# ConvNeXt-style block, then a windowed selective scan in four directions

A Trainium2 kernel in raw Bass, and a series of changes to it. Each change is traced through the code, then its result is given.

`layer0` runs a 7x7 depthwise convolution, normalisation, an MLP and a mixing step over row strips, and leaves its results in `act_d` and `base_d`. `layer1` walks over tiles of `TW` = 8 windows of 64 pixels, and each tile takes `STEPS1` = 48 scan steps over two orientations f, two directions h, six channel groups J and two halves s. In each step Activation writes decays into a slot of `state`, TensorE writes the inputs into one of two `dbu` tiles in PSUM, VectorE scans, GpSimd multiplies by `cc`, and TensorE sums the states into `yb`. The windows lie in `state` in a permuted order, which `decays`, `inputs`, `c_out` and `sum_states` all have to follow. Semaphore counts order all engines and DMAs, and each compute engine runs its own loop over tiles and steps with projections and normalisations of neighbouring tiles placed between the steps.

## The inputs

The reference program's inputs, by name, type and shape:

~~~text
x: float32 [32, 96, 56, 56]
L0_conv_conv_w: float32 [96, 1, 7, 7]
L0_conv_conv_b: float32 [96]
L0_conv_ln_g: float32 [96]
L0_conv_ln_b: float32 [96]
L0_conv_w1: float32 [96, 384]
L0_conv_b1: float32 [384]
L0_conv_w2: float32 [384, 96]
L0_conv_b2: float32 [96]
L0_conv_layer_scale: float32 [96, 1, 1]
L1_conv_gamma: float32 [96]
L1_conv_beta: float32 [96]
L1_conv_alpha: float32 []
L1_conv_ln1_g: float32 [96]
L1_conv_ln1_b: float32 [96]
L1_conv_in_proj_w: float32 [96, 384]
L1_conv_conv_w: float32 [192, 1, 3, 3]
L1_conv_conv_b: float32 [192]
L1_conv_x_proj_w: float32 [4, 38, 192]
L1_conv_dt_w: float32 [4, 192, 6]
L1_conv_dt_b: float32 [4, 192]
L1_conv_A_logs: float32 [768, 16]
L1_conv_Ds: float32 [768]
L1_conv_outnorm_g: float32 [192]
L1_conv_outnorm_b: float32 [192]
L1_conv_out_proj_w: float32 [192, 96]
~~~

## The kernel

This version passes the check below. Parts that the changes do not touch are left out, as marked.

~~~python
from contextlib import ExitStack
import concourse.bass as bass
from concourse import mybir
F32 = mybir.dt.float32
F32R = mybir.dt.float32r
ALU = mybir.AluOpType
ACT = mybir.ActivationFunctionType
C = 96
H = W = 56
PIX = H * W
ROWS = 8
RT = ROWS * W
NR = H // ROWS
STEPS = 2 * NR
HID = 4 * C
HC3 = HID // 128
TAPS = 7
HALF = TAPS // 2
PROWS = HALF + 1
PLOW = [0, TAPS - 1]
PCOLS = TAPS + len(PLOW)
XROWS = H + HALF
CS = 8
WPX = CS * CS
NWX = W // CS
WPI = (H // CS) * NWX
TW = 8
TOK = TW * WPX
DN = 2 * C
NS = 16
RK = 6
JB = 64
NJ = DN // JB
JC = 32
NJC = DN // JC
NG = 128 // JC
MG = NS // NG
WPS = TW // 2
STEP = WPS * MG * WPX
TQ = 64
NE = WPX // TQ
PHASE_J = [0, 1, 0, 1, 2, 3, 2, 3, 4, 5, 4, 5]
PHASE_H = [0, 0, 1, 1] * 3
LAST_STEP = [18, 22]
UPP = len(PHASE_J)
SPP = 2 * UPP
UNITS = 2 * UPP
STEPS1 = 2 * SPP
INPUTS = 2 * NE * NG
LNEPS = 1e-5
ROOT_RESET = 2.0 ** 45
A_LEAST = 1e-20
SP_B, SP_P = 5 / 6, 0.6
SP_SHIFT = 2.0 ** -21
SP_LEAST = 2.0 ** -80
NSLOT = 6
SCRATCH = 2048
def rev(ap, n):
    return ap[:, n - 1::-1]
def windows(ap):
    return ap.rearrange("p (w i j) -> p w i j", i=CS, j=CS)
def turned(ap):
    return ap.rearrange("p (w i j) -> p w j i", i=CS, j=CS)
def layer0(nc, x, conv_w, conv_b, ln_g, ln_b, w1, b1, w2, b2, layer_scale, gamma, beta, alpha, act_d, base_d):
    NB = x.shape[0]
    ctx = ExitStack()
    with ctx:
        def sb(name, shape, dt=F32):
            return ctx.enter_context(nc.sbuf_tensor(name, shape, dt))
        def ps(name, shape):
            return ctx.enter_context(nc.psum_tensor(name, shape, F32))
        def sem(name):
            return ctx.enter_context(nc.semaphore(name))
# ... lines 74 to 137 left out
        LOADS = (3 * PROWS + 1) * 16
        WLOADS = (3 * PROWS + 3 * HALF * len(PLOW) + 12) * 16
        with nc.Block() as block:
            @block.sync
            def _(sp):
                pixels = x.rearrange("b c h w -> b c (h w)")
                def load(b, par):
                    one = pixels[bass.ds(b, 1)].rearrange("a c f -> (a c) f")
                    for cb in range(3):
                        for s in range(PROWS):
                            top = (HALF - s) * W
                            sp.dma_start(shifted[32 * s:32 * s + 32, par, cb, top:top + PIX],
                                         one[32 * cb:32 * cb + 32, :]).then_inc(img_in[par], 16)
                    sp.dma_start(image[:, par, :], one).then_inc(img_in[par], 16)
                for par in range(2):
                    load(par, par)
                if NB > 2:
                    with sp.Fori(0, NB // 2 - 1, 1) as i:
                        for par in range(2):
                            sp.wait_ge(conv_done, i * STEPS + NR * (par + 1))
                            sp.wait_ge(mixed_done, i * STEPS + NR * (par + 1))
                            load(i * 2 + 2 + par, par)
            @block.gpsimd
# ... lines 161 to 202 left out
            def _(pe):
# ... lines 204 to 225 left out
                def normalise_1(n):
                    pe.wait_ge(h_done, n + 1)
                    nc.tensor.matmul(cen_p[:, 0:RT], center[:], h_sb[:], start=True, stop=True).then_inc(cen_done, 1)
                def normalise_2(n):
                    pe.wait_ge(sq_done, n + 1)
                    nc.tensor.matmul(var_p[:, 0:RT], mean[:], sq[:], start=True, stop=True).then_inc(var_done, 1)
                def conv_ahead(i, s, part, last):
                    if s >= STEPS:
# ... lines 234 to 241 left out
                def body(i, last=False):
                    for s in range(STEPS):
                        n = i * STEPS + s
                        more = not (last and s == STEPS - 1)
                        pe.wait_ge(xn_done, n + 1)
                        for k in range(HC3):
                            nc.tensor.matmul(hid_p[k][:, 0:RT], w1g[:, 128 * k:128 * k + 128], xn[:],
                                             start=True, stop=True).then_inc(up_done, 1)
                        if more:
                            normalise_1(n + 1)
                        conv_ahead(i, s + 2, 0, last)
                        if more:
                            normalise_2(n + 1)
                        conv_ahead(i, s + 2, 1, last)
                        for k in range(HC3):
                            pe.wait_ge(gelu_done, n * HC3 + k + 1)
                            done = nc.tensor.matmul(out_p[:, 0:RT], w2_s[:, k, :], hid[:, k, :],
                                                    start=k == 0, stop=k == HC3 - 1)
                        done.then_inc(down_done, 1)
                        conv_ahead(i, s + 2, 2, last)
# ... lines 262 to 272 left out
            def _(act):
                act.wait_ge(loaded_w, WLOADS)
                act.wait_ge(consts, 10)
                def squares(n):
                    act.wait_ge(cen_done, n + 1)
                    nc.scalar.activation(sq[:], cen_p[:, 0:RT], ACT.Square).then_inc(sq_done, 1)
                def deviation(n):
# ... lines 280 to 282 left out
                    act.wait_ge(lnv_done, n + 1)
                    nc.scalar.activation(rstd[:], lnv[:], ACT.Exp, scale=-0.5).then_inc(rstd_done, 1)
                def hidden(n):
                    for k in range(HC3):
# ... lines 287 to 295 left out
                def finish(i, par):
# ... lines 297 to 299 left out
                    act.wait_ge(ivar_done, b + 1)
                    nc.scalar.activation(istd[:, 1:2], istd[:, 0:1], ACT.Exp, scale=-0.5).then_inc(istd_done, 1)
                    act.wait_ge(scale_done, b + 1)
                    nc.scalar.activation(acted[:, par, :], mixed[:, par, :], ACT.Silu, scale=scale[:, par, 0:1],
                                         bias=scale[:, par, 1:2]).then_inc(acted_done, 1)
                act.wait_ge(w_built, 3)
                act.wait_ge(bias_done, 1)
                def body(i, first=False, last=False):
                    for s in range(STEPS):
                        n = i * STEPS + s
                        hidden(n)
                        if not (last and s == STEPS - 1):
                            squares(n + 1)
                            deviation(n + 1)
                        leave_mlp(n)
                        if s == 0 and not first:
                            finish(i - 1, 1)
                        if s == NR:
                            finish(i, 0)
# ... lines 319 to 327 left out
            def _(dve):
# ... lines 329 to 349 left out
                CUT = 14
                def conv_below(i, s, some):
# ... lines 352 to 356 left out
                    for q in some:
# ... lines 358 to 365 left out
                        if q < 2:
                            if rows < ROWS:
                                nc.vector.memset(whole[:, rows:ROWS, :], 0.0)
                            nc.vector.tensor_scalar(dst, src, weight, None, ALU.mult).then_inc(tap_done, 1)
                        else:
                            dve.wait_ge(tap_done, (i * STEPS + s) * len(dtaps) + q - 1)
                            nc.vector.scalar_tensor_tensor(dst, src, weight, dst, ALU.mult, ALU.add).then_inc(tap_done, 1)
                def add_below(i, s):
                    n = i * STEPS + s
# ... lines 375 to 418 left out
                every = range(len(dtaps))
                def body(i, first=False, last=False):
                    for s in range(STEPS):
                        more = s + 2 < STEPS or not last
                        ahead = (i, s + 2) if s + 2 < STEPS else (i + 1, s + 2 - STEPS)
                        if more:
                            conv_below(*ahead, every[:CUT])
                        if not (last and s == STEPS - 1):
                            normalise(i * STEPS + s + 1)
                        if more:
                            conv_below(*ahead, every[CUT:])
                        if not first and s % NR == 0:
                            dve.wait_ge(stored[s // NR], i * 32)
                        add_image(i, s // NR, s % NR)
                        if more:
                            add_below(*ahead)
                        if s == 0 and not first:
                            finish(i - 1, 1)
                        if s == NR:
                            finish(i, 0)
# ... lines 439 to 449 left out
ROW_ONE, ROW_B, ROW_C = RK, 16, 32
N_WLOADS = 4 + 4 + 3 + 1 + 4 * 2 + 2 * 2 * NJ * 5
N_CONSTS = 31 + 128 // TQ
PARTS = [(2 * JB, 0), (JB, 2 * JB)]
PP = [("cen", 1), ("var", 1), ("s10", 0), ("yf1", -1), ("d02", 0), ("ymean", -1), ("s11", 0), ("d10", 0),
      ("xin0", 1), ("xin1", 1), ("yvar", -1), ("s12", 0), ("d11", 0), ("cv0", 1), ("d12", 0), ("cv1", 1),
      ("xd0", 1), ("xd1", 1), ("s00", 1), ("z0", 1), ("z1", 1), ("yout", -1), ("s01", 1), ("d00", 1),
      ("s02", 1), ("yf0", 0), ("d01", 1)]
S_CEN, S_VAR, S_NORM = 1, 2, 4
S_YF, S_YMEAN, S_TAKEN, S_YSQ, S_YVAR, S_SCALED, S_AFFINE, S_GATED, S_YOUT, S_OUT = (
    {46: (0, 0), 6: (-1, 1)}, 8, 10, 11, 15, 17, [19, 20], 21, 34, 36)
S_XIN, S_CONV, S_SILU, S_XD, S_Z = [13, 14], [21, 26], 27, [28, 29], [32, 33]
CHAINS = [(4, 1, 0), (11, 1, 1), (18, 1, 2), (31, 0, 0), (38, 0, 1), (45, 0, 2)]
DUT = {12: (0, 1, 0), 20: (0, 1, 1), 25: (0, 1, 2), 40: (1, 0, 0), 47: (1, 0, 1), 7: (0, 0, 2)}
L_LOG, L_PROD, L_MIN, L_U = 1, 2, 5, 5
S_BT = {8: 1, 32: 0}
BUILD = {18: (0, 0), 19: (0, 2), 20: (0, 1), 21: (0, 3), 22: (1, 0), 23: (1, 2), 24: (1, 1), 25: (1, 3)}
S_YE = [10, 12, 18, 20, 26, 28]
AHEAD, LAG = 4, 4
def layer1(nc, ln_g, ln_b, in_w, conv_w, conv_b, xproj_w, dt_w, dt_b, A_logs, Ds, on_g, on_b, out_w, alpha,
           act_d, base_d, cd, out, NT):
    ctx = ExitStack()
    with ctx:
        def sb(name, shape, dt=F32):
            return ctx.enter_context(nc.sbuf_tensor(name, shape, dt))
        def ps(name, shape):
            return ctx.enter_context(nc.psum_tensor(name, shape, F32))
        def sem(name):
            return ctx.enter_context(nc.semaphore(name))
# ... lines 479 to 530 left out
        z = sb("z", [128, 2, TOK])
        in_l = state[0:C, 0, 0:2, :].rearrange("p w x -> p (w x)")[:, 0:4 * C]
        dbu = [ps(f"dbu{i}", [128, STEP]) for i in range(2)]
        yb = [ps(f"yb{i}", [128, TOK]) for i in range(2)]
        b_t = ps("b_t", [128, TOK])
        pp = ps("pp", [128, TOK])
        wl, consts, a_exp_done, a_built, wfold, wbias, wbiased = [
            sem(n + "_1") for n in "wl consts a_exp_done a_built wfold wbias wbiased".split()]
        pp_ready, pp_read = sem("pp_ready"), sem("pp_read")
        inputs_due = sem("inputs_due")
        (act_in, ln_done, rs_done, shifts, u_done, z_done) = [
            sem(n + "_1") for n in "act_in ln_done rs_done shifts u_done z_done".split()]
        (sp_exp, sp_ln, sp_act, sp_prod, sp_min, dl_done, hd_done, reset_done) = [
            sem(n + "_1") for n in "sp_exp sp_ln sp_act sp_prod sp_min dl_done hd_done reset_done".split()]
        dl_in = [sem(f"dl_in{j}") for j in range(NJ)]
        cd_in = [sem(f"cd_in{f}") for f in range(2)]
        cc_in = [[sem(f"cc_in{h}{s}") for s in range(2)] for h in range(2)]
        (bt_ready, dg_done, dbu_ready, da_done, scan_done, hc_done, ysum_done, ye_done) = [
            sem(n + "_1") for n in "bt_ready dg_done dbu_ready da_done scan_done hc_done ysum_done ye_done".split()]
        (ysq_done, yln_done, yrs_done, yaff_done, g_done, base_in, stored) = [
            sem(n + "_1") for n in "ysq_done yln_done yrs_done yaff_done g_done base_in stored".split()]
        SHIFTS = 9 * 16
        DUPS = 4 * NG * 16
        CDS = 4 * NG * 16
        CCS = NG * 16
        STORES = TW * 16
        def later(t):
            return not (isinstance(t, int) and t == 0)
        def has(t):
            return 0 <= t < NT if isinstance(t, int) else True
        def uses_before(b, name):
            at = [n for n, _ in PP].index(name)
            ahead = sum(off == 1 for _, off in PP)
# ... lines 564 to 576 left out
        def turned_by(T, f, j):
            name = f"d{f}{j}"
            return uses_before(T - dict(PP)[name], name)
        def unit(p):
            f, of_phase = p // SPP, p % SPP // 2
            return f, PHASE_J[of_phase], PHASE_H[of_phase], p // 2 % NSLOT, p % 2
        def block_of(ap, blk):
            return ap[:, 128 * blk:128 * blk + 128]
        def halves(ap):
            return ap.rearrange("p (k x) -> p k x", k=2)
        def by_place(ap):
            return ap.rearrange("p (k q t) -> p q k t", k=2, t=WPX)
        def chain(T, f, j):
            return T * (2 * NJ) + f * NJ + j
        def chains_at(b, p, lag):
            due = []
            for first, f, j in CHAINS:
                T = b + 1 - f - (first + lag) // STEPS1
# ... lines 595 to 599 left out
        with nc.Block() as block:
            @block.sync
            def _(sp):
                loads = []
                def load(dst, src):
                    loads.append(sp.dma_start(dst, src).then_inc(wl, 16))
                sp.wait_ge(consts, 2)
                load(in_l, in_w)
                load(lng[:, 0:1], ln_g.rearrange("(c a) -> c a", a=1))
# ... lines 609 to 638 left out
                def load_act(T):
                    src = act_d[:, bass.ds(T * TOK, TOK)]
                    sp.dma_start(xa[:], src).then_inc(act_in, 16)
                def load_base(b):
                    T = b - 1
                    if has(b + 1):
                        sp.wait_ge(pp_ready, uses_before(b, "cen") + 1)
                    else:
                        sp.wait_ge(stored, T * STORES)
                    src = base_d[:, bass.ds(T * TOK, TOK)]
                    sp.dma_start(res[:], src).then_inc(base_in, 16)
                def store(b):
                    T = b - 1
                    view = out.rearrange("b c (y i) (x j) -> b y x c i j", i=CS, j=CS)
                    places = []
                    for w in range(TW):
# ... lines 655 to 659 left out
                        else:
                            places.append(view[bass.ds(img, 1), bass.ds(y, 1), bass.ds(xx, 1)].rearrange(
                                "b y x c i j -> (b y x c) i j"))
                    sp.wait_ge(pp_read, uses_before(b, "yout") + 1)
                    for w, dst in enumerate(places):
                        sp.dma_start(dst, res[:, w * WPX:w * WPX + WPX].rearrange("c (i j) -> c i j", j=CS)
                                     ).then_inc(stored, 16)
                def shift_rows(b):
                    sp.wait_ge(pp_read, uses_before(b, "xin1") + 1)
                    for dy in range(3):
                        a, c = max(0, 1 - dy), CS - max(0, dy - 1)
                        for r in range(3):
                            src = xi[32 * r:32 * r + 32, :, :].rearrange("p m (w x) -> p (m w) x", x=WPX)
                            dst = xs[32 * dy:32 * dy + 32, 2 * r:2 * r + 2, :].rearrange("p m (w x) -> p (m w) x", x=WPX)
                            sp.dma_start(dst[:, :, a * CS:c * CS],
                                         src[:, :, (a + dy - 1) * CS:(c + dy - 1) * CS]).then_inc(shifts, 16)
                def both_halves(T, f, j):
                    sp.wait_ge(reset_done, chain(T, f, j) + 1)
                    for h in range(2):
                        for e in range(2):
                            top = JB * h + JC * e
                            for g in range(NG):
                                sp.dma_start(dl[JC * g:JC * g + JC, 2 * j + e, h, :],
                                             dd[top:top + JC, 0, :]).then_inc(dl_in[j], 16)
                def c_out(b, f):
                    sp.wait_ge(pp_read, uses_before(b, f"xd{f}") + 1)
                    for h in range(2):
                        for g in range(NG):
                            top = JB * h + ROW_C + MG * g
                            for k in range(2):
                                sp.dma_start(cd[f, h, g].rearrange("s (v k) m t -> k m (s v) t", k=2)[k],
                                             halves(xd[top:top + MG, f, :])[:, k, :].rearrange("m (q t) -> m q t", t=WPX)
                                             ).then_inc(cd_in[f], 16)
                def c_rows(T, f, h, s):
                    phase = T * 2 + f
                    if h == 0 and s == 0:
                        sp.wait_ge(cd_in[f], T * CDS + CDS)
                    if later(phase):
                        sp.wait_ge(hc_done, phase * SPP + (LAST_STEP[h] + s + 1 - SPP))
                    for g in range(NG):
                        sp.dma_start(cc[JC * g:JC * g + JC, h, s, :],
                                     cd[f, h, g, s].rearrange("w m t -> (w m t)").partition_broadcast(JC)
                                     ).then_inc(cc_in[h][s], 16)
                def body(b):
                    if has(b):
                        c_rows(b, 0, 1, 0)
                        c_rows(b, 0, 1, 1)
                    if has(b - 1):
                        load_base(b)
                    if has(b):
                        both_halves(b, 0, 2)
                        both_halves(b, 1, 0)
                    if has(b + 1):
                        shift_rows(b)
                    if has(b):
                        both_halves(b, 1, 1)
                        c_rows(b, 1, 0, 0)
                        c_rows(b, 1, 0, 1)
                        c_rows(b, 1, 1, 0)
                        both_halves(b, 1, 2)
                        c_rows(b, 1, 1, 1)
                    if has(b + 1):
                        c_out(b, 0)
                    if has(b - 1):
                        store(b)
                    if has(b + 1):
                        both_halves(b + 1, 0, 0)
                    if has(b + 2):
                        if has(b - 1):
                            sp.wait_ge(stored, b * STORES)
                        else:
                            sp.wait_ge(pp_ready, uses_before(b, "cen") + 1)
                        load_act(b + 2)
                    if has(b + 1):
                        c_rows(b + 1, 0, 0, 0)
                        both_halves(b + 1, 0, 1)
                        c_rows(b + 1, 0, 0, 1)
                        c_out(b, 1)
# ... lines 738 to 744 left out
                body(NT)
                sp.wait_ge(stored, NT * STORES)
            @block.gpsimd
            def _(pool):
                def fill_diag(dst, base, pattern, fill=1.0):
                    return nc.gpsimd.affine_select(out=dst, in_=dst, compare_op=ALU.not_equal, fill=fill, base=base,
                                                   pattern=pattern, channel_multiplier=1)
# ... lines 752 to 762 left out
                for h in range(2):
                    fill_diag(pick_b[:, NS * h:NS * h + NS], -(JB * h + ROW_B), [[-1, NS]]).then_inc(consts, 1)
                    n += 1
                for i in range(4):
                    if i:
                        pool.wait_ge(consts, n)
                    fill_diag(mask[:], -JC * i, [[-1, JC]]).then_inc(consts, 1)
                    n += 1
                    if i < WPX * 2 // TQ:
                        fill_diag(mask_q[:], -TQ * i, [[-1, TQ]]).then_inc(consts, 1)
                        n += 1
                    if i < 3:
                        fill_diag(eye3[:], -32 * i, [[-1, 32]]).then_inc(consts, 1)
                        n += 1
                    if i < 2:
                        fill_diag(one_row[:], -(JB * i + ROW_ONE), [[0, 1]]).then_inc(consts, 1)
                        n += 1
                assert n == N_CONSTS
                def times_c(b, p):
# ... lines 782 to 785 left out
                    its = state[:, slot, WPS * s:WPS * s + WPS, :].rearrange("p w x -> p (w x)")
                    nc.gpsimd.tensor_tensor(its, its, cc[:, h, s, :], ALU.mult).then_inc(hc_done, 1)
                def product(T, f, j):
                    pool.wait_ge(sp_act, chain(T, f, j) + 1)
                    nc.gpsimd.tensor_tensor(sp_y[:], sp_y[:], sp_w[:], ALU.mult).then_inc(sp_prod, 1)
                def step_size(T, f, j):
                    c = chain(T, f, j)
                    pool.wait_ge(sp_min, c + 1)
                    if j > 0:
                        pool.wait_ge(dl_in[j - 1], (T * 2 + f + 1) * DUPS)
                    elif later(T * 2 + f):
                        pool.wait_ge(dl_in[NJ - 1], (T * 2 + f) * DUPS)
                    nc.gpsimd.tensor_tensor(dd[:, 0, :], sp_r[:], sp_y[:], ALU.add).then_inc(dl_done, 1)
                def times_u(T, f, j):
# ... lines 800 to 812 left out
                def reset(T, f, j):
                    phase = T * 2 + f
                    pool.wait_ge(hd_done, chain(T, f, j) + 1)
                    if later(phase):
                        pool.wait_ge(da_done, phase * (UPP * MG) + (4 * j + 4 - UPP) * MG)
                    nc.gpsimd.tensor_tensor(dd[:, 0, 0::WPX], resets[:], resets[:], ALU.mult).then_inc(reset_done, 1)
                def gate(T):
                    pool.wait_ge(yaff_done, T * 2 + 2)
                    pool.wait_ge(z_done, T + 1)
                    nc.gpsimd.tensor_tensor(yf[:], yf[:], z[:], ALU.mult).then_inc(g_done, 1)
                def body(b):
                    for p in range(STEPS1):
                        if has(b):
                            times_c(b, p)
                        for T, f, j in chains_at(b, p, L_PROD):
                            product(T, f, j)
                        for T, f, j in chains_at(b, p, L_U):
                            step_size(T, f, j)
                            times_u(T, f, j)
                            reset(T, f, j)
                        if p == S_GATED and has(b - 1):
                            gate(b - 1)
# ... lines 835 to 841 left out
            def _(pe):
# ... lines 843 to 852 left out
                def inputs(T, p, e):
                    f, J, h, _, s = unit(p)
                    phase, j = T * 2 + f, J // 2
                    if e == 0:
                        if not (isinstance(T, int) and T == 0 and p < 2):
                            pe.wait_ge(scan_done, T * STEPS1 + p - 1)
                        if p % SPP // 2 in (0, 2):
                            pe.wait_ge(dg_done, phase * 8 + 4 * h + 2 * s + 2)
                        if p % SPP % 8 == 0:
                            pe.wait_ge(pp_read, turned_by(T, f, j) + 1)
                        pe.sem_inc(inputs_due, 1)
                    for k in range(2):
                        for v in range(2):
                            its = slice(JB * v + TQ * e, JB * v + TQ * e + TQ)
                            for g in range(NG):
                                dst = dbu[p % 2][JC * g:JC * g + JC, TOK * v + 256 * k:TOK * v + 256 * k + 256].rearrange(
                                    "p (m t) -> p m t", t=WPX)
                                col = 128 * (2 * k + s) + JB * h + JC * (J % 2)
                                last = nc.tensor.matmul(dst[:, :, TQ * e:TQ * e + TQ], du_t[its, j, col:col + JC],
                                                        dg[its, h, 2 * k + s, MG * TQ * g:MG * TQ * g + MG * TQ].rearrange(
                                                            "p (m t) -> p m t", t=TQ), start=True, stop=True)
                                if k == 1:
                                    last.then_inc(dbu_ready, 1)
                def first_halves_written(T, p):
                    pe.wait_ge(dbu_ready, (T * STEPS1 + p) * INPUTS + INPUTS // NE)
                def sum_states(T, p):
                    f, J, h, slot, s = unit(p)
                    bank = yb[J % 2]
                    pe.wait_ge(hc_done, T * STEPS1 + p + 1)
                    if s == 0 and h == 0 and (later(T) or 6 * f + J > 1):
                        pe.wait_ge(ye_done, T * (2 * NJC) + 6 * f + J - 1)
                    at = 128 * (1 - s if h else s)
                    for m in range(MG):
                        src = state[:, slot, WPS * s:WPS * s + WPS, m * WPX:m * WPX + WPX].rearrange(
                            "p (v k) t -> p k v t", k=2)
                        dst = halves(bank[JC * m:JC * m + JC, :])[:, :, at:at + 128].rearrange("p k (v t) -> p k v t", t=WPX)
                        last = nc.tensor.matmul(dst, mask[:], src[:, ::-1, ::-1, ::-1] if h else src,
                                                start=h == 0 and s == 0, stop=h == 1 and s == 1)
                    if h == 0 and f == 0:
                        last = nc.tensor.matmul(halves(bank[0:JC, :])[:, :, at:at + 128],
                                                skip_l[:, J // 2, JC * (J % 2):JC * (J % 2) + JC],
                                                halves(u[0:JB, J // 2, :])[:, :, at:at + 128], start=False, stop=False)
                    last.then_inc(ysum_done, 1)
                def b_columns(T, f):
                    phase = T * 2 + f
                    pe.wait_ge(pp_read, uses_before(T - 1, f"xd{f}") + 1)
                    if later(phase):
                        pe.wait_ge(dg_done, phase * 8)
                    for blk in range(4):
                        last = nc.tensor.matmul(b_t[:, 2 * NS * blk:2 * NS * blk + 2 * NS], block_of(xd[:, f, :], blk),
                                                pick_b[:], start=True, stop=True)
                    last.then_inc(bt_ready, 1)
# ... lines 905 to 908 left out
                def center_x(b):
                    T = b + 1
                    free_bank(b, "cen")
                    pe.wait_ge(act_in, T * 16 + 16)
                    nc.tensor.matmul(pp[0:C, :], center[:], xa[:], start=True, stop=True).then_inc(pp_ready, 1)
                def var_x(b):
                    free_bank(b, "var")
                    nc.tensor.matmul(pp[0:C, :], mean[:], sq[0:C, :], start=True, stop=True).then_inc(pp_ready, 1)
                def x_in(b, m):
                    free_bank(b, f"xin{m}")
                    nc.tensor.matmul(pp[0:C, :], in_g[:, C * m:C * m + C], xc[:], start=True,
                                     stop=True).then_inc(pp_ready, 1)
                def conv(b, part):
                    T = b + 1
# ... lines 923 to 943 left out
                def steps_of(b, f, j):
                    free_bank(b, f"s{f}{j}")
                    nc.tensor.matmul(pp[:], dt_l[:, f, j, :], xd[:, f, :], start=True, stop=True).then_inc(pp_ready, 1)
                def inputs_turned(b, T, f, j):
                    free_bank(b, f"d{f}{j}")
# ... lines 949 to 979 left out
                def front(b, p):
                    if has(b + 1):
                        if p == S_CEN:
                            center_x(b)
                        if p == S_VAR:
                            var_x(b)
                        if p in S_XIN:
                            x_in(b, S_XIN.index(p))
                        if p in S_CONV:
                            conv(b, S_CONV.index(p))
                        if p in S_XD:
                            x_dbl(b, S_XD.index(p))
                        if p in S_Z:
                            gate_in(b, S_Z.index(p))
                    if has(b - 1):
                        if p == S_YMEAN:
                            y_mean(b)
                        if p == S_YVAR:
                            y_var(b)
                        if p == S_YOUT:
                            y_out(b)
                    if p in S_YF:
                        back, part = S_YF[p]
                        if has(b + back):
                            y_whole(b, b + back, part)
                    for _, f, j in chains_at(b, p, 0):
                        steps_of(b, f, j)
                    if p in DUT:
                        ahead, f, j = DUT[p]
                        if has(b + ahead):
                            inputs_turned(b, b + ahead, f, j)
                    if p in S_BT:
                        f = S_BT[p]
                        if has(b + 1 - f):
                            b_columns(b + 1 - f, f)
                def body(b):
                    for p in range(STEPS1):
                        T, q = (b, p + 1) if p < STEPS1 - 1 else (b + 1, 0)
                        done = b if p >= LAG else b - 1
                        if has(T):
                            inputs(T, q, 0)
                        if has(done):
                            sum_states(done, (p - LAG) % STEPS1)
                        if has(T) and NE > 1:
                            first_halves_written(T, q)
                            inputs(T, q, 1)
                        front(b, p)
                body(-1)
                body(0)
                with pe.Fori(1, NT - 1, 1) as b:
                    body(b)
                body(NT - 1)
                body(NT)
            @block.scalar
            def _(act):
                act.wait_ge(wl, N_WLOADS * 16)
                act.wait_ge(consts, N_CONSTS)
                nc.scalar.preload_act_table_set("natural_log_exp_and_others")
                nc.scalar.activation(a_neg[:], a_neg[:], ACT.Exp).then_inc(a_exp_done, 1)
                act.wait_ge(wbias, 1)
                nc.scalar.activation(xbias[:], pp[0:C, 0:2], ACT.Copy).then_inc(wbiased, 1)
# ... lines 1041 to 1046 left out
                def decays(T, p):
                    f, J, h, slot, s = unit(p)
                    U = p // 2
                    if p % SPP % 8 == 0:
                        act.wait_ge(dl_in[J // 2], (T * 2 + f + 1) * DUPS)
                    if s == 0 and (later(T) or U >= NSLOT):
                        act.wait_ge(ysum_done, (T * UNITS + U - NSLOT) * 2 + 2)
                    k = f + 2 * h
                    for m in (2 * s, 2 * s + 1):
                        nc.scalar.activation(state[:, slot, :, m * WPX:m * WPX + WPX].rearrange(
                            "p (q k) t -> p q k t", k=2), by_place(dl[:, J, h, :]), ACT.Exp,
                                             scale=a_neg[:, k * NJC + J, m:m + 1]).then_inc(da_done, 1)
                def squares(b):
                    act.wait_ge(pp_ready, uses_before(b, "cen") + 1)
                    nc.scalar.activation(xc[:], pp[0:C, :], ACT.Copy)
                    nc.scalar.activation(sq[0:C, :], pp[0:C, :], ACT.Square).then_inc(pp_read, 1)
                def x_scale(b):
                    act.wait_ge(pp_ready, uses_before(b, "var") + 1)
                    nc.scalar.activation(sq[0:C, :], pp[0:C, :], ACT.Ln, bias=eps1[0:C, 0:1]).then_inc(ln_done, 1)
                    act.wait_ge(ln_done, b + 2)
                    nc.scalar.activation(pp[0:C, :], sq[0:C, :], ACT.Exp, scale=-0.5).then_inc(rs_done, 1)
                def x_in(b, m):
                    act.wait_ge(pp_ready, uses_before(b, f"xin{m}") + 1)
# ... lines 1070 to 1090 left out
                def xd_out(b, f):
                    act.wait_ge(pp_ready, uses_before(b, f"xd{f}") + 1)
                    if later(b + 1):
                        act.wait_ge(cd_in[f], (b + 1) * CDS)
                    for h in range(2):
                        rows = slice(JB * h, JB * h + JB)
# ... lines 1097 to 1106 left out
                def softplus(b, f, j):
# ... lines 1108 to 1114 left out
                    act.wait_ge(pp_read, use + 1)
                    nc.scalar.activation(sp_y[:], sp_a[:], ACT.Exp, scale=-1.0).then_inc(sp_exp, 1)
                def logarithms(T, f, j):
                    c = chain(T, f, j)
# ... lines 1119 to 1121 left out
                    act.wait_ge(sp_ln, c + 1)
                    nc.scalar.activation(sp_w[:], sp_w[:], ACT.Exp, scale=-SP_P).then_inc(sp_act, 1)
                def inputs_turned(b, T, f, j):
                    phase = T * 2 + f
                    act.wait_ge(pp_ready, uses_before(b, f"d{f}{j}") + 1)
                    if later(phase):
                        act.wait_ge(dbu_ready, phase * (SPP * INPUTS) + (8 * j + 8 - SPP) * INPUTS)
                    nc.scalar.activation(du_t[:, j, :], pp[:], ACT.Copy).then_inc(pp_read, 1)
                def y_bank(T, f, J):
                    act.wait_ge(ysum_done, T * STEPS1 + SPP * f + 2 * (UPP - PHASE_J[::-1].index(J)))
                    if f == 1 and J == 0 and has(T + 1):
                        act.wait_ge(shifts, (T + 2) * SHIFTS)
# ... lines 1134 to 1145 left out
                def y_scale(b):
                    act.wait_ge(pp_ready, uses_before(b, "yvar") + 1)
                    nc.scalar.activation(sq[:], pp[:], ACT.Ln, bias=eps1[:, 0:1]).then_inc(yln_done, 1)
                    act.wait_ge(yln_done, b)
                    nc.scalar.activation(pp[:], sq[:], ACT.Exp, scale=-0.5).then_inc(yrs_done, 1)
                def y_affine(b, part):
                    rows, _ = PARTS[part]
# ... lines 1153 to 1155 left out
                def body(b):
                    for p in range(STEPS1):
                        if p < STEPS1 - AHEAD and has(b):
                            decays(b, p + AHEAD)
                        if p >= STEPS1 - AHEAD and has(b + 1):
                            decays(b + 1, p + AHEAD - STEPS1)
                        for _, f, j in chains_at(b, p, 0):
                            softplus(b, f, j)
                        for T, f, j in chains_at(b, p, L_LOG):
                            logarithms(T, f, j)
                        if p in DUT:
                            ahead, f, j = DUT[p]
                            if has(b + ahead):
                                inputs_turned(b, b + ahead, f, j)
                        for f in range(2):
                            for J, due in enumerate(S_YE):
                                T = b - (due + SPP * f) // STEPS1
                                if (due + SPP * f) % STEPS1 == p and has(T):
                                    y_bank(T, f, J)
                        if p in S_YF:
                            back, part = S_YF[p]
                            if has(b + back):
                                y_whole(b, part)
                        if has(b - 1):
                            if p == S_YSQ:
                                y_squares(b)
                            if p == S_YVAR:
                                y_scale(b)
                            if p in S_AFFINE:
                                y_affine(b, S_AFFINE.index(p))
                        if has(b + 1):
                            if p == S_CEN:
                                squares(b)
                            if p == S_VAR:
                                x_scale(b)
                            if p in S_XIN:
                                x_in(b, S_XIN.index(p))
                            if p in S_CONV:
                                conv_out(b, S_CONV.index(p))
                            if p in S_XD:
                                xd_out(b, S_XD.index(p))
                            if p in S_Z:
                                gate_in(b, S_Z.index(p))
                        if p == S_SILU:
                            if has(b + 1):
                                conv_silu(b)
                            if has(b):
                                gate_silu(b)
                            nc.scalar.preload_act_table_set("natural_log_exp_and_others")
# ... lines 1205 to 1211 left out
            def _(dve):
# ... lines 1213 to 1219 left out
                dve.wait_ge(wfold, 1)
                nc.vector.tensor_tensor(skip_l[:], ident[0:JB, 0:JB].unsqueeze(1).broadcast_to([JB, NJ, JB]),
                                        dsum[:].unsqueeze(2).broadcast_to([JB, NJ, JB]), ALU.mult).then_inc(wfold, 1)
                dve.wait_ge(a_exp_done, 1)
                nc.vector.tensor_scalar(a_neg[:], a_neg[:], A_LEAST, -1.0, ALU.max, ALU.mult).then_inc(a_built, 1)
                def diagonals(T, f, h, blk):
                    phase = T * 2 + f
                    dve.wait_ge(bt_ready, phase + 1)
                    if later(phase):
                        dve.wait_ge(dbu_ready, phase * (SPP * INPUTS) + (LAST_STEP[h] + blk % 2 + 1 - SPP) * INPUTS)
                    col = 2 * NS * blk + NS * h
                    nc.vector.tensor_tensor(dg[:, h, blk, :].rearrange("p (n t) -> p n t", t=TQ),
                                            b_t[:, col:col + NS].unsqueeze(2).broadcast_to([128, NS, TQ]),
                                            mask_q[:].unsqueeze(1).broadcast_to([128, NS, TQ]), ALU.mult).then_inc(dg_done, 1)
                def scan(b, p):
                    _, _, _, slot, s = unit(p)
                    if s == 0:
                        dve.wait_ge(da_done, (b * UNITS + p // 2 + 1) * MG)
                    dve.wait_ge(dbu_ready, (b * STEPS1 + p + 1) * INPUTS)
                    its = state[:, slot, WPS * s:WPS * s + WPS, :].rearrange("p w x -> p (w x)")
                    nc.vector.tensor_tensor_scan(its, its, dbu[p % 2][:], 0.0, ALU.mult, ALU.add).then_inc(scan_done, 1)
                def lesser(T, f, j):
                    dve.wait_ge(sp_prod, chain(T, f, j) + 1)
# ... lines 1243 to 1262 left out
                def body(b):
                    for p in range(STEPS1):
                        for first, f in ((0, 1), (SPP, 0), (-SPP, 1)):
                            if p - first in BUILD:
                                T = b + 1 if first == SPP else b
                                if first < 0:
                                    f = 0
                                if has(T):
                                    diagonals(T, f, *BUILD[p - first])
                        if has(b + 1) and p == S_NORM:
                            normalise(b)
                        if has(b - 1):
                            if p == S_TAKEN:
                                take_mean(b)
                            if p == S_SCALED:
                                scale_y(b)
                            if p == S_OUT:
                                output(b)
                        for T, f, j in chains_at(b, p, L_MIN):
                            lesser(T, f, j)
                        if has(b):
                            scan(b, p)
# ... lines 1285 to 1293 left out
def program(nc, ap, out):
    NB = out.shape[0]
    act_d = nc.dram_tensor("act_d", (C, NB * PIX), F32, kind="Internal").ap()
    base_d = nc.dram_tensor("base_d", (C, NB * PIX), F32, kind="Internal").ap()
    alpha = ap["L1_conv_alpha"]
    layer0(nc, ap["x"], *[ap["L0_conv_" + n] for n in _L0], ap["L1_conv_gamma"], ap["L1_conv_beta"], alpha,
           act_d, base_d)
    cd = nc.dram_tensor("cd", (2, 2, NG, 2, WPS, MG, WPX), F32, kind="Internal").ap()
    layer1(nc, *[ap["L1_conv_" + n] for n in _L1], alpha, act_d, base_d, cd, out, NB * PIX // TOK)
def kernel(**inputs):
    import numpy as np
    import concourse.bacc as bacc
    from concourse.bass_utils import run_bass_kernel_spmd
    nc = bacc.Bacc("TRN2", target_bir_lowering=False, num_devices=1, dynamic_dma_scratch_size=SCRATCH)
    arrays, ap = {}, {}
    for name, value in inputs.items():
        a = np.ascontiguousarray(value)
        if a.ndim == 0:
            a = a.reshape(1)
        arrays["in_" + name] = a
        ap[name] = nc.dram_tensor("in_" + name, a.shape, mybir.dt.from_np(a.dtype), kind="ExternalInput").ap()
    out = nc.dram_tensor("out_0", arrays["in_x"].shape, F32, kind="ExternalOutput").ap()
    program(nc, ap, out)
    return run_bass_kernel_spmd(nc, [arrays], core_ids=[0]).results[0]["out_0"]
~~~

## The check

Each version is built for the chip and then run in the instruction-level simulator with its race detector on. The run must end, and the outputs must be finite and agree with the reference within bounds. A version can fail by a data race (a PSUM bank conflict among them), a semaphore race, a deadlock, NaN or inf, wrong values, a read of memory that it has not written, or a refusal by the build. The simulator fills memory that was never written with NaN and refuses most reads of bytes that still belong to an earlier tile.

## Change 1, to the kernel above

This one passes the check and is taken as given; some later changes start from it.

~~~diff
--- before.py
+++ after.py
@@ -537,7 +537,6 @@
         wl, consts, a_exp_done, a_built, wfold, wbias, wbiased = [
             sem(n + "_1") for n in "wl consts a_exp_done a_built wfold wbias wbiased".split()]
         pp_ready, pp_read = sem("pp_ready"), sem("pp_read")
-        inputs_due = sem("inputs_due")
         (act_in, ln_done, rs_done, shifts, u_done, z_done) = [
             sem(n + "_1") for n in "act_in ln_done rs_done shifts u_done z_done".split()]
         (sp_exp, sp_ln, sp_act, sp_prod, sp_min, dl_done, hd_done, reset_done) = [
@@ -860,7 +859,6 @@
                             pe.wait_ge(dg_done, phase * 8 + 4 * h + 2 * s + 2)
                         if p % SPP % 8 == 0:
                             pe.wait_ge(pp_read, turned_by(T, f, j) + 1)
-                        pe.sem_inc(inputs_due, 1)
                     for k in range(2):
                         for v in range(2):
                             its = slice(JB * v + TQ * e, JB * v + TQ * e + TQ)
~~~

## Change 2, on top of change 1

~~~diff
--- before.py
+++ after.py
@@ -37,7 +37,7 @@
 MG = NS // NG
 WPS = TW // 2
 STEP = WPS * MG * WPX
-TQ = 64
+TQ = 32
 NE = WPX // TQ
 PHASE_J = [0, 1, 0, 1, 2, 3, 2, 3, 4, 5, 4, 5]
 PHASE_H = [0, 0, 1, 1] * 3
@@ -54,7 +54,6 @@
 SP_SHIFT = 2.0 ** -21
 SP_LEAST = 2.0 ** -80
 NSLOT = 6
-SCRATCH = 2048
 def rev(ap, n):
     return ap[:, n - 1::-1]
 def windows(ap):
@@ -1302,7 +1301,7 @@
     import numpy as np
     import concourse.bacc as bacc
     from concourse.bass_utils import run_bass_kernel_spmd
-    nc = bacc.Bacc("TRN2", target_bir_lowering=False, num_devices=1, dynamic_dma_scratch_size=SCRATCH)
+    nc = bacc.Bacc("TRN2", target_bir_lowering=False, num_devices=1)
     arrays, ap = {}, {}
     for name, value in inputs.items():
         a = np.ascontiguousarray(value)
~~~

The change halves `TQ`, so that `inputs` runs in two passes per step, and lets the DMA scratch take its default size. Two things are to be checked: whether `first_halves_written` keeps the second pass off each `dbu` bank until the first pass has landed there, and whether the buffers, with `dg` sized by the new `TQ`, fit in SBUF beside the default scratch.

In bank v of `dbu[p % 2]`, pass 0 takes weights from partitions `JB * v` and pass 1 from `JB * v + 32`: different row tiles, same quadrants. A pass raises `dbu_ready` for k == 1 only, two v times four g, so 8; two passes make `INPUTS` = 16. Before every `inputs(T, q, 1)`, `first_halves_written` awaits `(T * STEPS1 + p) * INPUTS + INPUTS // NE`: all earlier steps plus these 8. The k = 0 matmuls stand earlier, and the Trainium skill's TensorE page says matmuls complete in program order. The next step on that tile awaits `scan_done` of a scan that awaited all 16.

`diagonals` views each of the 2 × 4 parts of `dg` as `NS` by `TQ` fp32, so `dg` falls from 32,768 to 16,384 bytes per partition. The skill's SBUF page gives the default scratch as 16 KiB, so it grows by no more than the 16,384 bytes that `dg` frees. `mask_q` gets four fills, as `128 // TQ` in `N_CONSTS` counts. Everything fits.

Verdict: it passes the check.

Result: the version passed the check.

## Change 3, on top of change 2

~~~diff
--- before.py
+++ after.py
@@ -462,7 +462,7 @@
 DUT = {12: (0, 1, 0), 20: (0, 1, 1), 25: (0, 1, 2), 40: (1, 0, 0), 47: (1, 0, 1), 7: (0, 0, 2)}
 L_LOG, L_PROD, L_MIN, L_U = 1, 2, 5, 5
 S_BT = {8: 1, 32: 0}
-BUILD = {18: (0, 0), 19: (0, 2), 20: (0, 1), 21: (0, 3), 22: (1, 0), 23: (1, 2), 24: (1, 1), 25: (1, 3)}
+BUILD = {18: (0, 0), 19: (0, 1), 20: (0, 2), 21: (0, 3), 22: (1, 0), 23: (1, 1), 24: (1, 2), 25: (1, 3)}
 S_YE = [10, 12, 18, 20, 26, 28]
 AHEAD, LAG = 4, 4
 def layer1(nc, ln_g, ln_b, in_w, conv_w, conv_b, xproj_w, dt_w, dt_b, A_logs, Ds, on_g, on_b, out_w, alpha,
@@ -548,8 +548,8 @@
         (ysq_done, yln_done, yrs_done, yaff_done, g_done, base_in, stored) = [
             sem(n + "_1") for n in "ysq_done yln_done yrs_done yaff_done g_done base_in stored".split()]
         SHIFTS = 9 * 16
-        DUPS = 4 * NG * 16
-        CDS = 4 * NG * 16
+        DUPS = 4 * 16
+        CDS = 2 * NG * 16
         CCS = NG * 16
         STORES = TW * 16
         def later(t):
@@ -684,10 +684,9 @@
                     for h in range(2):
                         for g in range(NG):
                             top = JB * h + ROW_C + MG * g
-                            for k in range(2):
-                                sp.dma_start(cd[f, h, g].rearrange("s (v k) m t -> k m (s v) t", k=2)[k],
-                                             halves(xd[top:top + MG, f, :])[:, k, :].rearrange("m (q t) -> m q t", t=WPX)
-                                             ).then_inc(cd_in[f], 16)
+                            sp.dma_start(cd[f, h, g].rearrange("s w m t -> m (s w) t"),
+                                         xd[top:top + MG, f, :].rearrange("m (w t) -> m w t", t=WPX)
+                                         ).then_inc(cd_in[f], 16)
                 def c_rows(T, f, h, s):
                     phase = T * 2 + f
                     if h == 0 and s == 0:
@@ -864,9 +863,9 @@
                             for g in range(NG):
                                 dst = dbu[p % 2][JC * g:JC * g + JC, TOK * v + 256 * k:TOK * v + 256 * k + 256].rearrange(
                                     "p (m t) -> p m t", t=WPX)
-                                col = 128 * (2 * k + s) + JB * h + JC * (J % 2)
+                                col = 128 * (2 * s + k) + JB * h + JC * (J % 2)
                                 last = nc.tensor.matmul(dst[:, :, TQ * e:TQ * e + TQ], du_t[its, j, col:col + JC],
-                                                        dg[its, h, 2 * k + s, MG * TQ * g:MG * TQ * g + MG * TQ].rearrange(
+                                                        dg[its, h, 2 * s + k, MG * TQ * g:MG * TQ * g + MG * TQ].rearrange(
                                                             "p (m t) -> p m t", t=TQ), start=True, stop=True)
                                 if k == 1:
                                     last.then_inc(dbu_ready, 1)
@@ -878,17 +877,15 @@
                     pe.wait_ge(hc_done, T * STEPS1 + p + 1)
                     if s == 0 and h == 0 and (later(T) or 6 * f + J > 1):
                         pe.wait_ge(ye_done, T * (2 * NJC) + 6 * f + J - 1)
-                    at = 128 * (1 - s if h else s)
+                    half = 256 * (1 - s if h else s)
                     for m in range(MG):
-                        src = state[:, slot, WPS * s:WPS * s + WPS, m * WPX:m * WPX + WPX].rearrange(
-                            "p (v k) t -> p k v t", k=2)
-                        dst = halves(bank[JC * m:JC * m + JC, :])[:, :, at:at + 128].rearrange("p k (v t) -> p k v t", t=WPX)
-                        last = nc.tensor.matmul(dst, mask[:], src[:, ::-1, ::-1, ::-1] if h else src,
+                        src = state[:, slot, WPS * s:WPS * s + WPS, m * WPX:m * WPX + WPX]
+                        dst = bank[JC * m:JC * m + JC, half:half + 256].rearrange("p (w t) -> p w t", t=WPX)
+                        last = nc.tensor.matmul(dst, mask[:], src[:, ::-1, ::-1] if h else src,
                                                 start=h == 0 and s == 0, stop=h == 1 and s == 1)
                     if h == 0 and f == 0:
-                        last = nc.tensor.matmul(halves(bank[0:JC, :])[:, :, at:at + 128],
-                                                skip_l[:, J // 2, JC * (J % 2):JC * (J % 2) + JC],
-                                                halves(u[0:JB, J // 2, :])[:, :, at:at + 128], start=False, stop=False)
+                        last = nc.tensor.matmul(bank[0:JC, half:half + 256], skip_l[:, J // 2, JC * (J % 2):JC * (J % 2) + JC],
+                                                u[0:JB, J // 2, half:half + 256], start=False, stop=False)
                     last.then_inc(ysum_done, 1)
                 def b_columns(T, f):
                     phase = T * 2 + f
@@ -1017,8 +1014,9 @@
                             inputs(T, q, 0)
                         if has(done):
                             sum_states(done, (p - LAG) % STEPS1)
+                        elif has(T) and NE > 1:
+                            first_halves_written(T, q)
                         if has(T) and NE > 1:
-                            first_halves_written(T, q)
                             inputs(T, q, 1)
                         front(b, p)
                 body(-1)
@@ -1050,8 +1048,8 @@
                         act.wait_ge(ysum_done, (T * UNITS + U - NSLOT) * 2 + 2)
                     k = f + 2 * h
                     for m in (2 * s, 2 * s + 1):
-                        nc.scalar.activation(state[:, slot, :, m * WPX:m * WPX + WPX].rearrange(
-                            "p (q k) t -> p q k t", k=2), by_place(dl[:, J, h, :]), ACT.Exp,
+                        nc.scalar.activation(state[:, slot, :, m * WPX:m * WPX + WPX],
+                                             dl[:, J, h, :].rearrange("p (w t) -> p w t", t=WPX), ACT.Exp,
                                              scale=a_neg[:, k * NJC + J, m:m + 1]).then_inc(da_done, 1)
                 def squares(b):
                     act.wait_ge(pp_ready, uses_before(b, "cen") + 1)
@@ -1223,7 +1221,7 @@
                     phase = T * 2 + f
                     dve.wait_ge(bt_ready, phase + 1)
                     if later(phase):
-                        dve.wait_ge(dbu_ready, phase * (SPP * INPUTS) + (LAST_STEP[h] + blk % 2 + 1 - SPP) * INPUTS)
+                        dve.wait_ge(dbu_ready, phase * (SPP * INPUTS) + (LAST_STEP[h] + blk // 2 + 1 - SPP) * INPUTS)
                     col = 2 * NS * blk + NS * h
                     nc.vector.tensor_tensor(dg[:, h, blk, :].rearrange("p (n t) -> p n t", t=TQ),
                                             b_t[:, col:col + NS].unsqueeze(2).broadcast_to([128, NS, TQ]),
~~~

The change renumbers the windows in `c_out`, `inputs`, `sum_states`, `decays` and `BUILD`, lowers `DUPS` and `CDS`, and makes `first_halves_written` conditional. Two things are to be checked: whether `DUPS` equals what one call of `both_halves` adds to `dl_in[j]`, and whether each position of `state` meets the same window in `dbu`, `dl`, `cc` and `bank`.

`both_halves` issues 2 h × 2 e × `NG` = 16 copies, each adding 16 to `dl_in[j]`, so one call adds 256. `DUPS` is now `4 * 16` = 64. `decays(0, 0)` awaits `dl_in[0]` >= 64 and reads `dl[:, 0, 0, :]`, which the first four copies fill. All 16 are in flight on one semaphore, with no wait between them. The Trainium skill's DMA page says a later DMA's early engine completions can fill such a count, so 64 can be reached while those four are unfinished.

`decays`, `c_out` and `sum_states` now keep window w at position w. `inputs` puts half v of block `2 * s + k`, window 4s + 2k + v, at column `TOK * v + 256 * k`, position 4s + 2v + k, so the middle two windows of a step are swapped. The conditional `first_halves_written` leaves a third fault, from step 5. Both come later: `scan(0, 0)` awaits the `da_done` of these decays, and step 5 awaits `scan_done`.

The wait on `dl_in[0]` is therefore a race.

Verdict: it fails with a semaphore race.

Result: the version failed with a semaphore race.

~~~text
SemaphoreRace: Activation (I-12932) waits for semaphore $154 dl_in0 >= 64, which can be met by SP (I-4869) (incremented it to 16), SP (I-4870) (incremented it to 32), SP (I-4871) (incremented it to 48), SP (I-4872) (incremented it to 64) and also by SP (I-4873) (incremented it to 80), SP (I-4874) (incremented it to 96), SP (I-4875) (incremented it to 112), SP (I-4876) (incremented it to 128): on hardware the wait may pass after either.
~~~

## Change 4, on top of change 1

~~~diff
--- before.py
+++ after.py
@@ -537,6 +537,7 @@
         wl, consts, a_exp_done, a_built, wfold, wbias, wbiased = [
             sem(n + "_1") for n in "wl consts a_exp_done a_built wfold wbias wbiased".split()]
         pp_ready, pp_read = sem("pp_ready"), sem("pp_read")
+        inputs_due = sem("inputs_due")
         (act_in, ln_done, rs_done, shifts, u_done, z_done) = [
             sem(n + "_1") for n in "act_in ln_done rs_done shifts u_done z_done".split()]
         (sp_exp, sp_ln, sp_act, sp_prod, sp_min, dl_done, hd_done, reset_done) = [
@@ -685,10 +686,9 @@
                     for h in range(2):
                         for g in range(NG):
                             top = JB * h + ROW_C + MG * g
-                            for k in range(2):
-                                sp.dma_start(cd[f, h, g].rearrange("s (v k) m t -> k m (s v) t", k=2)[k],
-                                             halves(xd[top:top + MG, f, :])[:, k, :].rearrange("m (q t) -> m q t", t=WPX)
-                                             ).then_inc(cd_in[f], 16)
+                            sp.dma_start(cd[f, h, g].rearrange("s w m t -> m (s w) t"),
+                                         xd[top:top + MG, f, :].rearrange("m (w t) -> m w t", t=WPX)
+                                         ).then_inc(cd_in[f], 16)
                 def c_rows(T, f, h, s):
                     phase = T * 2 + f
                     if h == 0 and s == 0:
@@ -865,9 +865,9 @@
                             for g in range(NG):
                                 dst = dbu[p % 2][JC * g:JC * g + JC, TOK * v + 256 * k:TOK * v + 256 * k + 256].rearrange(
                                     "p (m t) -> p m t", t=WPX)
-                                col = 128 * (2 * k + s) + JB * h + JC * (J % 2)
+                                col = 128 * (2 * s + k) + JB * h + JC * (J % 2)
                                 last = nc.tensor.matmul(dst[:, :, TQ * e:TQ * e + TQ], du_t[its, j, col:col + JC],
-                                                        dg[its, h, 2 * k + s, MG * TQ * g:MG * TQ * g + MG * TQ].rearrange(
+                                                        dg[its, h, 2 * s + k, MG * TQ * g:MG * TQ * g + MG * TQ].rearrange(
                                                             "p (m t) -> p m t", t=TQ), start=True, stop=True)
                                 if k == 1:
                                     last.then_inc(dbu_ready, 1)
~~~

The change merges the two copies per group in `c_out` into one, indexes blocks as `2 * s + k` in `inputs`, and declares `inputs_due` again. Two things are to be checked: whether the blocks of `du_t` and `dg` that `inputs` reads are already built and follow the window order of `state`, and whether `cd_in[f]` reaches every multiple of `CDS` that is awaited.

`BUILD` makes VectorE build the h = 0 blocks of `dg` in the order 0, 2, 1, 3. At step 0 of tile 0, `inputs` awaits `dg_done` >= `phase * 8 + 4 * h + 2 * s + 2` = 2, which means blocks 0 and 2. It now reads `2 * s + k`, blocks 0 and 1. Block 1 is the third build, and at phase 0 `diagonals` waits only on `bt_ready`, so TensorE's read of block 1 and VectorE's write of it have no order. The order of windows breaks too: s = 0, k = 1, v = 0 brings window 2 to position 1, where `by_place` in `decays` puts window 4.

`c_out` now issues 2 h × `NG` = 8 copies, 128 counts, while `CDS` stays 256. `c_rows(0, 0, 0, 0)` would hold SP for good, because later copies stand behind it on SP. But `both_halves(0, 0, 0)` is issued before that wait, and step 0 of `inputs` awaits only `dg_done` and `pp_read`. The race on `dg` is met first; a stall shows only once every engine has stopped.

Verdict: it fails with a data race.

Result: the version failed with a data race.

~~~text
RaceCondition: Single-core race (core 0)
WRITE(dg) without proper synchronization with prior op READ(dg) which is PE instruction #7897, but this WRITE is only synchronized with PE instructions through #7883.
Prior Instruction I-6690 :  PE Matmult out=[dt.float32@dbu0_set+256:[[1024, 32], [1, 256]]] in=[dt.float32@dg_set+1024:[[8192, 64], [1, 256]], dt.float32@du_t_set+128:[[1536, 64], [1, 32]]] start_tensor_calc=True stop_tensor_calc=True tile_size=(64, 32) tile_position=(0, 0)  update:S[dbu_ready_1]++1
Current Instruction I-11740 : DVE TensorTensor wait:S[bt_ready_1]>=1 out=[dt.float32@dg_set+1024:[[8192, 128], [1, 1024]]] in=[dt.float32@b_t_set+32:[[512, 128], [1, 16], [0, 64]], dt.float32@mask_q_set:[[64, 128], [0, 16], [1, 64]]] op=AluOpType.mult  update:S[dg_done_1]++1
~~~
